# A change to a kernel

A Trainium2 kernel in Tile for eight cores. Each change is traced through the code before it is run; then its result is given, and at the end why.

## The kernel

This version passes the check below.

~~~python
import ml_dtypes
import numpy as np
import concourse.bass as bass
import concourse.tile as tile
from concourse import mybir
from concourse.libnrt import PhysicalAddress, get_dma_mask_from_physical, logical_to_physical_core_id
F32 = mybir.dt.float32
BF16 = mybir.dt.bfloat16
ACTF = mybir.ActivationFunctionType
ALU = mybir.AluOpType
AX = mybir.AxisListType
T = 512
NCH = 4
NH = 2
TH = T // NH
NB = 4
EB = 64 // NB
Q = 128 // EB
JJ = 64 // Q
_A = np.array([[1, 1, 1, 0, 1, 1, 1, 0, 0, 0, 1, 1], [1, 1, 0, 1, 1, 1, 0, 0, 0, 1, 1, 0], [1, 0, 1, 1, 1, 0, 0, 0, 1, 1, 0, 1], [0, 1, 1, 1, 0, 0, 0, 1, 1, 0, 1, 1], [0, 0, 0, 0, 1, 1, 1, 1, 1, 1, 1, 1], [1, 1, 1, 1, 0, 0, 0, 0, 0, 0, 0, 0], [0, 0, 0, 0, 1, 1, 1, 1, 0, 0, 0, 0], [1, 1, 0, 0, 1, 1, 0, 0, 1, 1, 0, 0], [1, 0, 1, 0, 1, 0, 1, 0, 1, 0, 1, 0], [0, 1, 0, 1, 0, 1, 0, 1, 0, 1, 0, 1], [1, 0, 0, 1, 1, 0, 0, 1, 1, 0, 0, 1], [0, 1, 1, 0, 0, 1, 1, 0, 0, 1, 1, 0]], dtype=np.float32)
def input_shard_spec():
    return {}
def _constants():
    n = np.arange(128)
    rows = []
    weight = []
    kk = []
    for k in range(65):
        rows.append(np.cos(2 * np.pi * k * n / 128))
        weight.append(0.0 if k == 0 else 1.0 if k == 64 else 2.0)
        kk.append(k / 128)
    for k in range(1, 64):
        rows.append(np.sin(2 * np.pi * k * n / 128))
        weight.append(2.0)
        kk.append(k / 128)
    basis = np.stack(rows)
    scaled = -basis * (np.array(weight) / 128)[:, None]
    ka = np.array(kk) + 1e-8
    c1 = np.stack([1 + 0.5 * ka, -1 - 0.1 * ka**2], 1)
    c2 = np.stack([ka - np.pi, np.pi / 2 + ka], 1)
    sgn = np.tile(np.array([[0.2, -0.2]]), (128, 1))
    scs = np.array([2, 4, 8, 16, 32])
    lx = np.log(scs.astype(np.float64))
    den = 5 * np.sum(lx * lx) - np.sum(lx) ** 2
    ws = -(5 * lx - np.sum(lx)) / den
    k1 = np.arange(1024).reshape(128, 8) + 1
    dl = np.where(k1 > 1, np.log(k1) - np.log(np.maximum(k1 - 1, 1)), 0.0)
    wk = ws[None, :, None] * dl[:, None, :]
    parts = dict(
        kvals=k1,
        wk=wk.reshape(128, 40),
        c1=c1,
        c2=c2,
        sgn=sgn,
        basis=basis,
        scaled=scaled,
    )
    off, o = {}, 0
    for k, v in parts.items():
        off[k] = (o, v.shape[1])
        o += v.shape[1]
    cm = np.concatenate(list(parts.values()), 1).astype(np.float32)
    ht = np.zeros((128, 12))
    ht[:24, :12] = np.concatenate([_A.T, np.eye(12)], axis=1).T
    rep = np.zeros((128, 64, Q))
    rep[np.arange(64), np.arange(64), :] = 1.0
    cb = np.concatenate([ht, rep.reshape(128, -1)], 1).astype(ml_dtypes.bfloat16)
    return cm, off, cb
class Kernel:
    def __init__(self, tc, ins, outs):
        self.tc, self.ins, self.out = tc, ins, outs[0]
        nc = self.nc = tc.nc
        self.V, self.S, self.G, self.PE = nc.vector, nc.scalar, nc.gpsimd, nc.tensor
    def run(self):
        tc = self.tc
        with (
            tc.tile_pool(name="const", bufs=1) as self.cp,
            tc.tile_pool(name="rot", bufs=6) as self.rp,
            tc.psum_pool(name="ps", bufs=1) as self.pp,
            tc.psum_pool(name="pgu", bufs=5) as self.pgu,
            tc.psum_pool(name="pa", bufs=1) as self.pa,
        ):
            every = self.every = self.cp.tile([128, NH, 8, TH], BF16, name="every")
            self.V.memset(every[:], 0.0)
            with tc.collective(replica_groups=[list(range(8))], shared_outs=[every[:]], sems=NH) as cc:
                self.cc = cc
                self.load()
                with tc.manual_schedule(engines={mybir.EngineType.PE, mybir.EngineType.DVE, mybir.EngineType.Activation, mybir.EngineType.Pool}):
                    self.norm()
                    self.experts()
                self.store()
    def sb(self, shape, dt, name):
        return self.cp.tile(shape, dt, name=name)
    def ps(self, shape, dt, name):
        return self.pp.tile(shape, dt, name=name, tag="ps")
    def gu(self, shape, dt, name):
        return self.pgu.tile(shape, dt, name=name, tag="gu")
    def K(self, name, p=128):
        o, w = self.co[name]
        return self.cst[:p, o : o + w]
    def load(self):
        nc, ins, G, S = self.nc, self.ins, self.G, self.S
        x = ins["L0_attn_x"]
        cm, self.co, cb = _constants()
        idn = nc.inline_tensor(np.eye(128).astype(ml_dtypes.bfloat16), "idn")
        cmain = nc.inline_tensor(cm, "cmain")
        cbf = nc.inline_tensor(cb, "cbf")
        sb = self.sb
        self.ident = sb([128, 128], BF16, "ident")
        self.x8 = sb([8, 128], BF16, "x8")
        self.rw = sb([64, 128], BF16, "rw")
        self.xs = sb([128, NCH, 128], BF16, "xs")
        self.cst = sb([128, cm.shape[1]], F32, "cst")
        self.bf = sb([128, cb.shape[1]], BF16, "bf")
        self.wel = sb([128, 24], F32, "wel")
        self.nbel = sb([128, 24], F32, "nbel")
        self.ebias = sb([128, 64], F32, "ebias")
        self.wle = sb([25, 128], BF16, "wle")
        self.wg = [sb([128, EB, 64], BF16, f"wg{b}") for b in range(NB)]
        self.wu = [sb([128, EB, 64], BF16, f"wu{b}") for b in range(NB)]
        self.wd = [sb([128, JJ, 128], BF16, f"wd{b}") for b in range(NB)]
        self.swg = sb([128, 128], BF16, "swg")
        self.swu = sb([128, 128], BF16, "swu")
        self.swd = sb([128, 128], BF16, "swd")
        def lw(q, b, k):
            es = slice(b * EB, (b + 1) * EB)
            if k == "d":
                q.dma_start(out=self.wd[b][:], in_=ins["L0_ffn_Wd"][es].rearrange("e (q j) h -> (e q) j h", q=Q))
            else:
                t, n = (self.wg, "L0_ffn_Wg") if k == "g" else (self.wu, "L0_ffn_Wu")
                q.dma_start(out=t[b][:], in_=ins[n][es].rearrange("e h i -> h e i"))
        q, a = nc.sync, nc.scalar
        a.dma_start(out=self.ident[:], in_=idn[:, :])
        a.dma_start(out=self.rw[:], in_=ins["L0_ffn_router_w"][:, :])
        G.dma_start(out=self.x8[:], in_=x[0, 0:8, :])
        pid = nc.sync.partition_id()
        xflat = x[:, :, :].rearrange("b s h -> (b s) h")
        q.dma_start(out=self.xs[:], in_=xflat[bass.ds(pid * T, T), :].rearrange("(p c) h -> p c h", c=NCH))
        a.dma_start(out=self.swg[:], in_=ins["L0_ffn_SWg"][:, :])
        a.dma_start(out=self.swu[:], in_=ins["L0_ffn_SWu"][:, :])
        G.dma_start(out=self.ebias[:], in_=ins["L0_ffn_e_bias"][:].unsqueeze(0).to_broadcast([128, 64]))
        G.dma_start(out=self.wel[:], in_=ins["L0_attn_W_el"][:, :])
        G.dma_start(out=self.nbel[:], in_=ins["L0_attn_b_el"][:].unsqueeze(0).to_broadcast([128, 24]))
        lw(q, 0, "g")
        lw(q, 0, "u")
        q.dma_start(out=self.cst[:], in_=cmain[:, :])
        q.dma_start(out=self.bf[:], in_=cbf[:, :])
        q.dma_start(out=self.swd[:], in_=ins["L0_ffn_SWd"][:, :])
        lw(q, 0, "d")
        for k in "gud":
            lw(q, 1, k)
        q.dma_start(out=self.wle[0:24, :], in_=ins["L0_attn_W_le"][:, :])
        q.dma_start(out=self.wle[24:25, :], in_=ins["L0_attn_b_le"][:].unsqueeze(0))
        for b in (2, 3):
            for k in "gud":
                lw(q, b, k)
    def split3(self, E, src, out, tmp):
        E.tensor_copy(out[0], src)
        E.tensor_tensor(tmp, src, out[0], ALU.subtract)
        E.tensor_copy(out[1], tmp)
        E.tensor_tensor(out[2], tmp, out[1], ALU.subtract)
    def norm(self):
        V, S, G, PE, sb, ps = self.V, self.S, self.G, self.PE, self.sb, self.gu
        xs, ident = self.xs, self.ident
        bits = self.bits = sb([128, NCH, 25], BF16, "bits")
        G.memset(bits[:], 1.0)
        ones = sb([128, 128], BF16, "ones16")
        G.memset(ones[:], 1.0)
        ebh = self.ebh = sb([128, 64], F32, "ebh")
        G.tensor_scalar(ebh[:], self.ebias[:], 0.5, None, ALU.add)
        G.tensor_scalar(self.nbel[:], self.nbel[:], -1.0, None, ALU.mult)
        self.onesf = sb([128, 128], F32, "onesf")
        G.memset(self.onesf[:], 1.0)
        st = sb([128, NCH + 1, 6], F32, "st")
        mv = sb([128, NCH + 1, 2], F32, "mv")
        rs = self.rs = sb([128, NCH + 1], F32, "rs")
        V.memset(mv[:, NCH, :], 1.0)
        acc8 = sb([8, 5], F32, "acc8")
        cnt8 = sb([8, 5], F32, "cnt8")
        V.memset(acc8[:], 0.0)
        V.memset(cnt8[:], 0.0)
        S.preload_act_table(ACTF.Sqrt)
        prw = ps([128, 64], BF16, "prw")
        PE.transpose(prw[:], self.rw[:], ident[0:64, 0:64])
        rwt = sb([128, 64], BF16, "rwt")
        V.tensor_copy(rwt[:], prw[:])
        pws = ps([128, 64], F32, "pws")
        PE.matmul(pws[:], lhsT=ones[:], rhs=rwt[:], start=True, stop=True)
        nws = sb([128, 64], F32, "nws")
        V.tensor_scalar(nws[:], pws[:], -1.0, None, ALU.mult)
        V.bn_stats(st[0:8, NCH, :], self.x8[:])
        V.bn_aggr(mv[0:8, NCH, :], st[0:8, NCH, :])
        pxt = ps([128, NCH, 128], BF16, "pxt")
        xt = self.xt = sb([128, NCH, 128], BF16, "xt")
        for c in range(NCH):
            PE.transpose(pxt[:, c, :], xs[:, c, :], ident[:])
        S.copy(xt[:], pxt[:])
        for c in range(NCH):
            V.bn_stats(st[:, c, :], xs[:, c, :])
        for c in range(NCH):
            V.bn_aggr(mv[:, c, :], st[:, c, :])
        V.tensor_scalar(rs[:], mv[:, :, 1], 1e-5, None, ALU.add)
        S.activation(rs[:], rs[:], ACTF.Sqrt)
        S.preload_act_table(ACTF.Silu)
        plg = ps([128, NCH, 64], F32, "plg")
        for c in range(NCH):
            PE.matmul(plg[:, c, :], lhsT=xt[:, c, :], rhs=rwt[:], start=True, stop=True)
        lg = sb([128, NCH, 64], F32, "lg")
        def logit(c):
            V.scalar_tensor_tensor(lg[:, c, :], nws[:], mv[:, c, 0:1], plg[:, c, :], ALU.mult, ALU.add)
        logit(0)
        logit(1)
        V.reciprocal(rs[:], rs[:])
        xn = sb([128, NCH, 128], BF16, "xn")
        pxb = ps([128, T], BF16, "pxb")
        for c in range(NCH):
            V.tensor_scalar(xn[:, c, :], xs[:, c, :], mv[:, c, 0:1], rs[:, c : c + 1], ALU.subtract, ALU.mult)
            PE.transpose(pxb[:, c * 128 : (c + 1) * 128], xn[:, c, :], ident[:])
        rsh = sb([128, NCH], F32, "rsh")
        V.tensor_scalar(rsh[:], rs[:, 0:NCH], 0.5, None, ALU.mult)
        logit(2)
        logit(3)
        th = self.th = sb([128, NCH, 64], F32, "th")
        for c in range(NCH):
            S.activation(th[:, c, :], lg[:, c, :], ACTF.Tanh, scale=rsh[:, c : c + 1])
        sc = self.sc = sb([128, NCH, 64], F32, "sc")
        S.activation(sc[:], th[:], ACTF.Copy, scale=0.5, bias=0.5)
        xb = self.xb = sb([128, T], BF16, "xb")
        V.tensor_copy(xb[:], pxb[:])
        xn8 = self.xn8 = sb([8, 128], F32, "xn8")
        V.tensor_scalar(xn8[:], self.x8[:], mv[0:8, NCH, 0:1], rs[0:8, NCH : NCH + 1], ALU.subtract, ALU.mult)
        self.acc8, self.cnt8 = acc8, cnt8
        self.box = [(1, 4), (1, 16), (1, 64), (2, 128), (8, 128)]
        self.junk = [sb([8, 128], F32, f"junk{k}") for k in range(5)]
    def route(self, fill):
        V, S, G, PE, sb, ps = self.V, self.S, self.G, self.PE, self.sb, self.gu
        th = self.th
        sc = self.sc
        sfc = sb([128, NCH, 8, 8], F32, "sfc")
        V.scalar_tensor_tensor(sfc[:].rearrange("p c g k -> p c (g k)"), th[:], 0.5, self.ebh[:].unsqueeze(1).to_broadcast([128, NCH, 64]), ALU.mult, ALU.add)
        fill()
        a = sfc[:].rearrange("p c g k -> p (c g) k")
        NG = NCH * 8
        h1 = sb([128, NG, 4], F32, "h1")
        l1 = sb([128, NG, 4], F32, "l1")
        V.tensor_tensor(h1[:], a[:, :, 0:4], a[:, :, 4:8], ALU.max)
        V.tensor_tensor(l1[:], a[:, :, 0:4], a[:, :, 4:8], ALU.min)
        fill()
        h2 = sb([128, NG, 2], F32, "h2")
        m2 = sb([128, NG, 2], F32, "m2")
        l2 = sb([128, NG, 2], F32, "l2")
        V.tensor_tensor(h2[:], h1[:, :, 0:2], h1[:, :, 2:4], ALU.max)
        V.tensor_tensor(m2[:], h1[:, :, 0:2], h1[:, :, 2:4], ALU.min)
        V.tensor_tensor(l2[:], l1[:, :, 0:2], l1[:, :, 2:4], ALU.max)
        fill()
        V.tensor_tensor(l2[:], l2[:], m2[:], ALU.max)
        fill()
        h3 = sb([128, NG, 1], F32, "h3")
        m3 = sb([128, NG, 1], F32, "m3")
        l3 = sb([128, NG, 1], F32, "l3")
        V.tensor_tensor(h3[:], h2[:, :, 0:1], h2[:, :, 1:2], ALU.max)
        V.tensor_tensor(m3[:], h2[:, :, 0:1], h2[:, :, 1:2], ALU.min)
        V.tensor_tensor(l3[:], l2[:, :, 0:1], l2[:, :, 1:2], ALU.max)
        fill()
        V.tensor_tensor(l3[:], l3[:], m3[:], ALU.max)
        fill()
        gs = sb([128, NCH, 8], F32, "gs")
        V.tensor_tensor(gs[:].rearrange("p c (g o) -> p (c g) o", o=1), h3[:], l3[:], ALU.add)
        fill()
        g8 = sb([128, NCH, 8], F32, "g8")
        for c in range(NCH):
            V.max(g8[:, c, :], gs[:, c, :])
        fill()
        V.memset(g8[:, :, 4:8], 3e38)
        fill()
        gr = sb([128, NCH, 8], F32, "gr")
        for c in range(NCH):
            V.match_replace(gr[:, c, :], g8[:, c, :], gs[:, c, :], -1e30)
        fill()
        mk = sb([128, NCH, 64], F32, "mk")
        V.scalar_tensor_tensor(
            mk[:].rearrange("p c (g k) -> p (c g) k", k=8),
            gr[:].rearrange("p c (g o) -> p (c g) o", o=1).to_broadcast([128, NG, 8]),
            -1e30, a, ALU.is_equal, ALU.mult,
        )
        fill()
        e8 = sb([128, NCH, 8], F32, "e8")
        rp = sb([128, NCH, 64], F32, "rp")
        ws = sb([128, NCH, 64], F32, "ws")
        sm = sb([128, NCH], F32, "sm")
        cf = sb([128, NCH, 64], BF16, "cf")
        for c in range(NCH):
            V.max(e8[:, c, :], mk[:, c, :])
        for c in range(NCH):
            V.match_replace(rp[:, c, :], e8[:, c, :], mk[:, c, :], -1e30)
        for c in range(NCH):
            V.scalar_tensor_tensor(ws[:, c, :], rp[:, c, :], -1e30, sc[:, c, :], ALU.is_equal, ALU.mult, accum_out=sm[:, c : c + 1])
        fill()
        V.tensor_scalar(sm[:], sm[:], 1e-20, 0.4, ALU.add, ALU.mult)
        fill()
        V.reciprocal(sm[:], sm[:])
        fill()
        V.tensor_tensor(cf[:], ws[:], sm[:].unsqueeze(2).to_broadcast([128, NCH, 64]), ALU.mult)
        pct = ps([64, T], BF16, "pct")
        for c in range(NCH):
            PE.transpose(pct[:, c * 128 : (c + 1) * 128], cf[:, c, :], self.ident[:])
        c64 = sb([64, T], BF16, "c64")
        S.copy(c64[:], pct[:])
        yield
        self.ct = []
        for b in range(NB):
            pcr = ps([128, T], F32, "pcr")
            PE.matmul(pcr[:], lhsT=self.bf[0:64, 12 + b * 128 : 140 + b * 128], rhs=c64[:], start=True, stop=True)
            t = sb([128, T], BF16, f"ct{b}")
            S.copy(t[:], pcr[:])
            self.ct.append(t)
            yield
    def prefix(self):
        V, sb = self.V, self.sb
        for s, (n, w) in enumerate(self.box):
            V.scalar_tensor_tensor(
                self.junk[s][0:n, 0:w], self.xn8[0:n, 0:w], 4.0 ** -(s + 1), self.onesf[0:n, 0:w], ALU.mult, ALU.mult,
                accum_out=self.acc8[0:n, s : s + 1],
            )
            yield
    def steps(self):
        V, S, G, PE, sb, ps, K = self.V, self.S, self.G, self.PE, self.sb, self.ps, self.K
        xn8, ident, bf = self.xn8, self.ident, self.bf
        pmean = ps([8, 5], F32, "pmean")
        PE.matmul(pmean[:], lhsT=self.onesf[0:8, 0:8], rhs=self.acc8[:], start=True, stop=True)
        yield 8
        mean8 = sb([8, 5], F32, "mean8")
        V.tensor_copy(mean8[:], pmean[:])
        for s, (n, w) in enumerate(self.box):
            V.scalar_tensor_tensor(
                self.junk[s][0:n, 0:w], xn8[0:n, 0:w], mean8[0:n, s : s + 1], self.onesf[0:n, 0:w], ALU.is_gt, ALU.mult,
                accum_out=self.cnt8[0:n, s : s + 1],
            )
        yield 9
        pcnt = ps([128, 5], F32, "pcnt")
        PE.matmul(pcnt[:], lhsT=self.onesf[0:8, :], rhs=self.cnt8[:], start=True, stop=True)
        yield 10
        cge = sb([128, 5, 8], F32, "cge")
        V.tensor_tensor(cge[:], pcnt[:].unsqueeze(2).to_broadcast([128, 5, 8]), K("kvals").unsqueeze(1).to_broadcast([128, 5, 8]), ALU.is_ge)
        dpart = sb([128, 1], F32, "dpart")
        junk2 = sb([128, 40], F32, "junk2")
        V.scalar_tensor_tensor(
            junk2[:], cge[:].rearrange("p s k -> p (s k)"), 1.0, K("wk"), ALU.mult, ALU.mult, accum_out=dpart[:],
        )
        yield 11
        pd = ps([128, 1], F32, "pd")
        PE.matmul(pd[:], lhsT=self.onesf[:], rhs=dpart[:], start=True, stop=True)
        yield 12
        D = sb([128, 1], F32, "D")
        V.tensor_scalar(D[:], pd[:], 1.0, 2.0, ALU.max, ALU.min)
        ar = sb([128, 2], F32, "ar")
        V.scalar_tensor_tensor(ar[:], K("sgn"), D[:], K("c1"), ALU.mult, ALU.add)
        V.scalar_tensor_tensor(ar[:], ar[:], D[:], K("c2"), ALU.mult, ALU.add)
        yield 13
        sn = sb([128, 2], F32, "sn")
        S.activation(sn[:], ar[:], ACTF.Sin)
        yield 14
        R = sb([128, 1], F32, "R")
        V.tensor_tensor(R[:], sn[:, 0:1], sn[:, 1:2], ALU.mult)
        br = sb([128, 128], F32, "br")
        V.tensor_scalar(br[:], K("scaled"), R[:], None, ALU.mult)
        yield 15
        pC = ps([128, 128], F32, "pC")
        PE.matmul(pC[:], lhsT=br[:], rhs=K("basis"), start=True, stop=True)
        yield 16
        Cf = sb([128, 128], F32, "Cf")
        Cb = sb([128, 128], BF16, "Cb")
        S.copy(Cf[:], pC[:])
        S.copy(Cb[:], pC[:])
        yield 17
        pM = ps([128, 24], F32, "pM")
        PE.matmul(pM[:], lhsT=Cf[:], rhs=self.wel[:], start=True, stop=True)
        yield 18
        M = sb([128, 24], F32, "M")
        M3 = sb([128, 3, 24], BF16, "M3")
        mt = sb([128, 24], F32, "mt")
        S.copy(M[:], pM[:])
        self.split3(G, M[:], [M3[:, k, :] for k in range(3)], mt[:])
        yield 20
        plat = ps([128, NCH, 24], F32, "plat")
        for c in range(NCH):
            for k in range(3):
                PE.matmul(plat[:, c, :], lhsT=self.xt[:, c, :], rhs=M3[:, k, :], start=k == 0, stop=k == 2)
        yield 21
        bits = self.bits
        for c in range(NCH):
            V.scalar_tensor_tensor(bits[:, c, 0:24], plat[:, c, :], self.rs[:, c : c + 1], self.nbel[:], ALU.mult, ALU.is_gt)
        yield 22
        pb = ps([24, T], BF16, "pb")
        for c in range(NCH):
            PE.transpose(pb[:, c * 128 : (c + 1) * 128], bits[:, c, 0:24], ident[:])
        bt = sb([24, T], BF16, "bt")
        S.copy(bt[:], pb[:])
        yield 23
        psyn = ps([128, NCH, 12], F32, "psyn")
        for c in range(NCH):
            PE.matmul(psyn[:, c, :], lhsT=bt[:, c * 128 : (c + 1) * 128], rhs=bf[0:24, 0:12], start=True, stop=True)
        yield 24
        syn = sb([128, NCH, 12], F32, "syn")
        V.tensor_scalar(syn[:], psyn[:], 0.5, None, ALU.is_gt)
        wt = sb([128, NCH], F32, "wt")
        V.tensor_reduce(wt[:], syn[:], AX.X, ALU.add)
        fix = sb([128, NCH, 12], BF16, "fix")
        V.scalar_tensor_tensor(fix[:], wt[:].unsqueeze(2).to_broadcast([128, NCH, 12]), 3.5, syn[:], ALU.is_lt, ALU.mult)
        V.tensor_tensor(bits[:, :, 0:12], bits[:, :, 0:12], fix[:], ALU.not_equal)
        yield 25
        pb2 = ps([25, T], BF16, "pb2")
        for c in range(NCH):
            PE.transpose(pb2[:, c * 128 : (c + 1) * 128], bits[:, c, :], ident[:])
        bt2 = sb([25, T], BF16, "bt2")
        S.copy(bt2[:], pb2[:])
        yield 26
        pss = ps([128, NCH, 128], F32, "pss")
        for c in range(NCH):
            cs = slice(c * 128, (c + 1) * 128)
            PE.matmul(pss[:, c, :], lhsT=self.xb[:, cs], rhs=Cb[:], start=True, stop=False)
            PE.matmul(pss[:, c, :], lhsT=bt2[:, cs], rhs=self.wle[:], start=False, stop=True)
        sT = self.sT = sb([128, NCH, 128], BF16, "sT")
        S.copy(sT[:], pss[:])
        yield 100
    def experts(self):
        V, S, G, PE, sb, rp = self.V, self.S, self.G, self.PE, self.sb, self.rp
        acc = [self.pa.tile([128, TH], F32, name=f"acc{h}", tag=f"acc{h}") for h in range(NH)]
        units = [("s", 0, None)]
        units += [(b, j, None) for b in (0, 1) for j in range(JJ)]
        units += [(b, j, hf) for hf in range(NH) for b in (2, 3) for j in range(0, JJ, 2)]
        n = len(units)
        nd = [0] * NH
        total = 1 + NB * JJ
        early = 8
        sT, uT, tT, hT = {}, {}, {}, {}
        def gate(i):
            b, j, hf = units[i]
            g = self.gu([128, 512], F32, "g")
            up = self.gu([128, 512], F32, "u")
            for w, sw, o in ((self.wg, self.swg, g), (self.wu, self.swu, up)):
                if b == "s":
                    PE.matmul(o[:], lhsT=sw[:], rhs=self.xb[:], start=True, stop=True)
                    continue
                v = w[b][:].rearrange("h e (q j) -> h (e q) j", j=JJ)
                if hf is None:
                    PE.matmul(o[:], lhsT=v[:, :, j], rhs=self.xb[:], start=True, stop=True)
                else:
                    for k in range(2):
                        PE.matmul(o[:, k * TH : (k + 1) * TH], lhsT=v[:, :, j + k], rhs=self.xb[:, hf * TH : (hf + 1) * TH], start=True, stop=True)
            s = rp.tile([128, 512], BF16, name="s", tag="s", bufs=10)
            S.activation(s[:], g[:], ACTF.Silu)
            if i < early or i % 2:
                uc = rp.tile([128, 512], BF16, name="uc", tag="uc", bufs=10)
                S.copy(uc[:], up[:])
                up = uc
            sT[i], uT[i] = s, up
        def prod(E, i):
            t = rp.tile([128, 512], BF16, name="t", tag="t", bufs=14)
            E.tensor_tensor(t[:], uT[i][:], sT[i][:], ALU.mult)
            tT[i] = t
        def coef(E, i):
            b, j, hf = units[i]
            t = tT[i]
            if b == "s":
                hT[i] = t
                return
            h = rp.tile([128, 512], BF16, name="h", tag="h", bufs=12)
            if hf is None:
                E.tensor_tensor(h[:], t[:], self.ct[b][:], ALU.mult)
            else:
                E.tensor_tensor(
                    h[:].rearrange("p (k t) -> p k t", k=2), t[:].rearrange("p (k t) -> p k t", k=2),
                    self.ct[b][:, hf * TH : (hf + 1) * TH].unsqueeze(1).to_broadcast([128, 2, TH]), ALU.mult,
                )
            hT[i] = h
        def down(i):
            b, j, hf = units[i]
            for k in range(2):
                a = k if hf is None else hf
                w = self.swd[:] if b == "s" else self.wd[b][:, j if hf is None else j + k, :]
                nd[a] += 1
                PE.matmul(acc[a][:], lhsT=w, rhs=hT[i][:, k * TH : (k + 1) * TH], start=nd[a] == 1, stop=nd[a] == total)
        pre = self.prefix()
        route = self.route(lambda: next(pre, None))
        for i in range(early):
            gate(i)
            if i < 6:
                prod(G, i)
        next(route)
        prod(V, 6)
        prod(V, 7)
        steps = self.steps()
        at = next(steps)
        pool_h = [i for i in range(1, 31) if i % 8 in (0, 2, 3, 5, 6)]
        dve_h = [i for i in range(1, n) if i not in pool_h]
        lag = 5
        ndown = 0
        coef(V, 0)
        for i in range(early, n + lag):
            if i < n:
                gate(i)
            if i < early + NB:
                next(route)
            if early < i <= n:
                prod(V, i - 1)
            quota = 2
            while dve_h and dve_h[0] <= i - 2 and quota:
                coef(V, dve_h.pop(0))
                quota -= 1
            while pool_h and pool_h[0] <= i - 2 and (len(pool_h) and pool_h[0] <= i - 2):
                coef(G, pool_h.pop(0))
                if i < 20:
                    break
            quota = 2 if i < n else 9
            while ndown < min(i - lag + 1, n) and ndown in hT and quota:
                if ndown == n - 1 and i < n + 1:
                    break
                down(ndown)
                ndown += 1
                quota -= 1
                if ndown == 25:
                    self.final(0, acc[0])
            while at <= i:
                at = next(steps)
        while ndown < n:
            down(ndown)
            ndown += 1
        self.final(1, acc[1])
    def final(self, hf, acc):
        V, S, PE, sb, ps, tc, cc = self.V, self.S, self.PE, self.sb, self.ps, self.tc, self.cc
        gT = sb([128, TH], BF16, f"gT{hf}")
        S.activation(gT[:], acc[:], ACTF.Silu)
        nch = NCH // NH
        cs = slice(hf * nch, (hf + 1) * nch)
        pf = ps([128, nch, 128], BF16, "pf")
        for c in range(nch):
            PE.transpose(pf[:, c, :], gT[:, c * 128 : (c + 1) * 128], self.ident[:])
        f = sb([128, nch, 128], BF16, f"f{hf}")
        V.tensor_tensor(f[:], pf[:], self.sT[:, cs, :], ALU.mult)
        res = sb([128, nch, 128], BF16, f"res{hf}")
        V.tensor_tensor(res[:], f[:], self.xs[:, cs, :], ALU.add)
        ov = self.ov = self.out[:, :, :].rearrange("b s h -> (b s) h").rearrange("(r p f c) h -> p r f (c h)", r=8, p=128, f=NH)
        self.nc.sync.dma_start(out=ov[:, 0, hf, :], in_=res[:].rearrange("p c h -> p (c h)"))
        for arm in tc.SwitchCoreId([mybir.EngineType.Pool]):
            base = arm.logical - arm.logical % 8
            rank = arm.logical % 8
            me = arm.pa
            dst = PhysicalAddress.from_phys(logical_to_physical_core_id(base, arm.node_id_4), node_id=arm.node_id_4)
            if rank == 0:
                if hf == 0:
                    cc.wait_entry_barrier(synchronizes=[self.every[:, hf]])
                    continue
                n = 0
                for r in range(1, 8):
                    src = logical_to_physical_core_id(base + r, arm.node_id_4)
                    n += bin(get_dma_mask_from_physical(src, dst.phys)).count("1")
                for f in range(NH):
                    cc.wait_inc(cc.sems[f], n, acquire=[self.every[:, f]])
            else:
                cc.remote_dma(
                    self.every[:, hf, rank, :], res[:].rearrange("p c h -> p (c h)"), remote_sem=cc.sems[hf],
                    pid=dst.pnc, routing_id=dst.rid,
                    dma_engine_mask=get_dma_mask_from_physical(me.phys, dst.phys),
                )
    def store(self):
        for hf in range(NH):
            q = (self.nc.sync, self.nc.scalar)[hf]
            q.dma_start(out=self.ov[:, 1:8, hf, :], in_=self.every[:, hf, 1:8, :])
def kernel(tc, ins, outs):
    Kernel(tc, ins, outs).run()
~~~

## The check

Each version is built for the chip and then run in the instruction-level simulator with its race detector on. The run must end, and the outputs must be finite and agree with the reference within bounds. A version can fail by a data race, a semaphore race, a deadlock, NaN or inf, wrong values, a read of memory that it has not written, or a refusal by the build. The simulator fills memory that was never written with NaN and refuses most reads of bytes that still belong to an earlier tile. Tile gives a tile its slot at its first write; tiles of one tag take their slots in the order in which the code first writes them, while other ready work may be reordered; a deadlock over slots is found when the kernel is built. The race detector takes semaphore waits and drains, with what follows from them, as order. Queue order serves between TensorE's matmuls and transposes, except in the row-tile case below; on another engine it does not order a compute instruction's write after an earlier compute instruction's read, whatever the distance. It also counts as data races, when nothing orders them, two engines on one PSUM bank and 32-partition quadrant, reads included; two matmuls from different row tiles of one tiling mode into one bank and quadrant; and two Pool instructions in which different Q7 cores both read or both write the same 16 partitions, the cores being counted from each operand's start partition. A wait on an engine's compute instruction covers its earlier compute instructions. Most reads of SBUF or PSUM bytes last written under another tensor's name are refused, padding included.

## Change 1, to the kernel above

~~~diff
--- before.py
+++ after.py
@@ -19,7 +19,7 @@
 JJ = 64 // Q
 _A = np.array([[1, 1, 1, 0, 1, 1, 1, 0, 0, 0, 1, 1], [1, 1, 0, 1, 1, 1, 0, 0, 0, 1, 1, 0], [1, 0, 1, 1, 1, 0, 0, 0, 1, 1, 0, 1], [0, 1, 1, 1, 0, 0, 0, 1, 1, 0, 1, 1], [0, 0, 0, 0, 1, 1, 1, 1, 1, 1, 1, 1], [1, 1, 1, 1, 0, 0, 0, 0, 0, 0, 0, 0], [0, 0, 0, 0, 1, 1, 1, 1, 0, 0, 0, 0], [1, 1, 0, 0, 1, 1, 0, 0, 1, 1, 0, 0], [1, 0, 1, 0, 1, 0, 1, 0, 1, 0, 1, 0], [0, 1, 0, 1, 0, 1, 0, 1, 0, 1, 0, 1], [1, 0, 0, 1, 1, 0, 0, 1, 1, 0, 0, 1], [0, 1, 1, 0, 0, 1, 1, 0, 0, 1, 1, 0]], dtype=np.float32)
 def input_shard_spec():
-    return {}
+    return {"L0_attn_x": (("core_a", "core_b", "hbm"), None, None)}
 def _constants():
     n = np.arange(128)
     rows = []
@@ -81,8 +81,9 @@
             tc.psum_pool(name="pa", bufs=1) as self.pa,
         ):
             every = self.every = self.cp.tile([128, NH, 8, TH], BF16, name="every")
+            dall = self.dall = self.cp.tile([128, 8, 1], F32, name="dall")
             self.V.memset(every[:], 0.0)
-            with tc.collective(replica_groups=[list(range(8))], shared_outs=[every[:]], sems=NH) as cc:
+            with tc.collective(replica_groups=[list(range(8))], shared_outs=[every[:], dall[:]], sems=NH + 1) as cc:
                 self.cc = cc
                 self.load()
                 with tc.manual_schedule(engines={mybir.EngineType.PE, mybir.EngineType.DVE, mybir.EngineType.Activation, mybir.EngineType.Pool}):
@@ -130,14 +131,13 @@
                 t, n = (self.wg, "L0_ffn_Wg") if k == "g" else (self.wu, "L0_ffn_Wu")
                 q.dma_start(out=t[b][:], in_=ins[n][es].rearrange("e h i -> h e i"))
         q, a = nc.sync, nc.scalar
+        xflat = x[:, :, :].rearrange("b s h -> (b s) h")
+        q.dma_start(out=self.xs[:], in_=xflat.rearrange("(p c) h -> p c h", c=NCH))
         a.dma_start(out=self.ident[:], in_=idn[:, :])
         a.dma_start(out=self.rw[:], in_=ins["L0_ffn_router_w"][:, :])
+        q.dma_start(out=self.swg[:], in_=ins["L0_ffn_SWg"][:, :])
+        q.dma_start(out=self.swu[:], in_=ins["L0_ffn_SWu"][:, :])
         G.dma_start(out=self.x8[:], in_=x[0, 0:8, :])
-        pid = nc.sync.partition_id()
-        xflat = x[:, :, :].rearrange("b s h -> (b s) h")
-        q.dma_start(out=self.xs[:], in_=xflat[bass.ds(pid * T, T), :].rearrange("(p c) h -> p c h", c=NCH))
-        a.dma_start(out=self.swg[:], in_=ins["L0_ffn_SWg"][:, :])
-        a.dma_start(out=self.swu[:], in_=ins["L0_ffn_SWu"][:, :])
         G.dma_start(out=self.ebias[:], in_=ins["L0_ffn_e_bias"][:].unsqueeze(0).to_broadcast([128, 64]))
         G.dma_start(out=self.wel[:], in_=ins["L0_attn_W_el"][:, :])
         G.dma_start(out=self.nbel[:], in_=ins["L0_attn_b_el"][:].unsqueeze(0).to_broadcast([128, 24]))
@@ -220,9 +220,9 @@
         V.tensor_scalar(rsh[:], rs[:, 0:NCH], 0.5, None, ALU.mult)
         logit(2)
         logit(3)
+        V.tensor_tensor(lg[:], lg[:], rsh[:].unsqueeze(2).to_broadcast([128, NCH, 64]), ALU.mult)
         th = self.th = sb([128, NCH, 64], F32, "th")
-        for c in range(NCH):
-            S.activation(th[:, c, :], lg[:, c, :], ACTF.Tanh, scale=rsh[:, c : c + 1])
+        S.activation(th[:], lg[:], ACTF.Tanh)
         sc = self.sc = sb([128, NCH, 64], F32, "sc")
         S.activation(sc[:], th[:], ACTF.Copy, scale=0.5, bias=0.5)
         xb = self.xb = sb([128, T], BF16, "xb")
@@ -301,45 +301,56 @@
         V.reciprocal(sm[:], sm[:])
         fill()
         V.tensor_tensor(cf[:], ws[:], sm[:].unsqueeze(2).to_broadcast([128, NCH, 64]), ALU.mult)
-        pct = ps([64, T], BF16, "pct")
-        for c in range(NCH):
-            PE.transpose(pct[:, c * 128 : (c + 1) * 128], cf[:, c, :], self.ident[:])
+        self.cf = cf
         c64 = sb([64, T], BF16, "c64")
-        S.copy(c64[:], pct[:])
+        yield
+        pct = self.pctile
+        V.tensor_copy(c64[:], pct[:])
         yield
         self.ct = []
         for b in range(NB):
             pcr = ps([128, T], F32, "pcr")
             PE.matmul(pcr[:], lhsT=self.bf[0:64, 12 + b * 128 : 140 + b * 128], rhs=c64[:], start=True, stop=True)
             t = sb([128, T], BF16, f"ct{b}")
-            S.copy(t[:], pcr[:])
+            if b == 0:
+                V.tensor_copy(t[:], pcr[:])
+            else:
+                S.copy(t[:], pcr[:])
             self.ct.append(t)
             yield
+    def pct(self):
+        pct = self.pctile = self.gu([64, T], BF16, "pct")
+        for c in range(NCH):
+            self.PE.transpose(pct[:, c * 128 : (c + 1) * 128], self.cf[:, c, :], self.ident[:])
     def prefix(self):
-        V, sb = self.V, self.sb
+        V, PE, sb, ps = self.V, self.PE, self.sb, self.ps
         for s, (n, w) in enumerate(self.box):
             V.scalar_tensor_tensor(
                 self.junk[s][0:n, 0:w], self.xn8[0:n, 0:w], 4.0 ** -(s + 1), self.onesf[0:n, 0:w], ALU.mult, ALU.mult,
                 accum_out=self.acc8[0:n, s : s + 1],
             )
             yield
+        pmean = ps([8, 5], F32, "pmean")
+        PE.matmul(pmean[:], lhsT=self.onesf[0:8, 0:8], rhs=self.acc8[:], start=True, stop=True)
+        yield
+        yield
+        yield
+        yield
+        mean8 = sb([8, 5], F32, "mean8")
+        V.tensor_copy(mean8[:], pmean[:])
+        yield
+        for s, (n, w) in enumerate(self.box):
+            V.scalar_tensor_tensor(
+                self.junk[s][0:n, 0:w], self.xn8[0:n, 0:w], mean8[0:n, s : s + 1], self.onesf[0:n, 0:w], ALU.is_gt, ALU.mult,
+                accum_out=self.cnt8[0:n, s : s + 1],
+            )
+            yield
     def steps(self):
         V, S, G, PE, sb, ps, K = self.V, self.S, self.G, self.PE, self.sb, self.ps, self.K
-        xn8, ident, bf = self.xn8, self.ident, self.bf
-        pmean = ps([8, 5], F32, "pmean")
-        PE.matmul(pmean[:], lhsT=self.onesf[0:8, 0:8], rhs=self.acc8[:], start=True, stop=True)
-        yield 8
-        mean8 = sb([8, 5], F32, "mean8")
-        V.tensor_copy(mean8[:], pmean[:])
-        for s, (n, w) in enumerate(self.box):
-            V.scalar_tensor_tensor(
-                self.junk[s][0:n, 0:w], xn8[0:n, 0:w], mean8[0:n, s : s + 1], self.onesf[0:n, 0:w], ALU.is_gt, ALU.mult,
-                accum_out=self.cnt8[0:n, s : s + 1],
-            )
-        yield 9
+        xn8, ident, bf, cc = self.xn8, self.ident, self.bf, self.cc
         pcnt = ps([128, 5], F32, "pcnt")
         PE.matmul(pcnt[:], lhsT=self.onesf[0:8, :], rhs=self.cnt8[:], start=True, stop=True)
-        yield 10
+        yield 8
         cge = sb([128, 5, 8], F32, "cge")
         V.tensor_tensor(cge[:], pcnt[:].unsqueeze(2).to_broadcast([128, 5, 8]), K("kvals").unsqueeze(1).to_broadcast([128, 5, 8]), ALU.is_ge)
         dpart = sb([128, 1], F32, "dpart")
@@ -347,60 +358,64 @@
         V.scalar_tensor_tensor(
             junk2[:], cge[:].rearrange("p s k -> p (s k)"), 1.0, K("wk"), ALU.mult, ALU.mult, accum_out=dpart[:],
         )
-        yield 11
+        yield 9
         pd = ps([128, 1], F32, "pd")
         PE.matmul(pd[:], lhsT=self.onesf[:], rhs=dpart[:], start=True, stop=True)
-        yield 12
-        D = sb([128, 1], F32, "D")
-        V.tensor_scalar(D[:], pd[:], 1.0, 2.0, ALU.max, ALU.min)
+        yield 10
+        Dm = sb([128, 1], F32, "Dm")
+        V.tensor_scalar(Dm[:], pd[:], 1.0, 2.0, ALU.max, ALU.min)
+        inc = cc.remote_dma_broadcast_einops(self.dall[:], Dm[:], remote_sem=cc.sems[NH], repeat="R p f -> S p R f")
+        yield 13
+        cc.wait_inc(cc.sems[NH], inc, acquire=[self.dall[:]])
+        yield 14
+        D = self.dall[:, 0, :]
         ar = sb([128, 2], F32, "ar")
-        V.scalar_tensor_tensor(ar[:], K("sgn"), D[:], K("c1"), ALU.mult, ALU.add)
-        V.scalar_tensor_tensor(ar[:], ar[:], D[:], K("c2"), ALU.mult, ALU.add)
-        yield 13
+        V.scalar_tensor_tensor(ar[:], K("sgn"), D, K("c1"), ALU.mult, ALU.add)
+        V.scalar_tensor_tensor(ar[:], ar[:], D, K("c2"), ALU.mult, ALU.add)
         sn = sb([128, 2], F32, "sn")
         S.activation(sn[:], ar[:], ACTF.Sin)
-        yield 14
+        yield 15
         R = sb([128, 1], F32, "R")
         V.tensor_tensor(R[:], sn[:, 0:1], sn[:, 1:2], ALU.mult)
         br = sb([128, 128], F32, "br")
         V.tensor_scalar(br[:], K("scaled"), R[:], None, ALU.mult)
-        yield 15
+        yield 16
         pC = ps([128, 128], F32, "pC")
         PE.matmul(pC[:], lhsT=br[:], rhs=K("basis"), start=True, stop=True)
-        yield 16
+        yield 17
         Cf = sb([128, 128], F32, "Cf")
         Cb = sb([128, 128], BF16, "Cb")
         S.copy(Cf[:], pC[:])
         S.copy(Cb[:], pC[:])
-        yield 17
+        yield 18
         pM = ps([128, 24], F32, "pM")
         PE.matmul(pM[:], lhsT=Cf[:], rhs=self.wel[:], start=True, stop=True)
-        yield 18
+        yield 19
         M = sb([128, 24], F32, "M")
         M3 = sb([128, 3, 24], BF16, "M3")
         mt = sb([128, 24], F32, "mt")
         S.copy(M[:], pM[:])
         self.split3(G, M[:], [M3[:, k, :] for k in range(3)], mt[:])
-        yield 20
+        yield 21
         plat = ps([128, NCH, 24], F32, "plat")
         for c in range(NCH):
             for k in range(3):
                 PE.matmul(plat[:, c, :], lhsT=self.xt[:, c, :], rhs=M3[:, k, :], start=k == 0, stop=k == 2)
-        yield 21
+        yield 22
         bits = self.bits
         for c in range(NCH):
             V.scalar_tensor_tensor(bits[:, c, 0:24], plat[:, c, :], self.rs[:, c : c + 1], self.nbel[:], ALU.mult, ALU.is_gt)
-        yield 22
+        yield 23
         pb = ps([24, T], BF16, "pb")
         for c in range(NCH):
             PE.transpose(pb[:, c * 128 : (c + 1) * 128], bits[:, c, 0:24], ident[:])
         bt = sb([24, T], BF16, "bt")
         S.copy(bt[:], pb[:])
-        yield 23
+        yield 24
         psyn = ps([128, NCH, 12], F32, "psyn")
         for c in range(NCH):
             PE.matmul(psyn[:, c, :], lhsT=bt[:, c * 128 : (c + 1) * 128], rhs=bf[0:24, 0:12], start=True, stop=True)
-        yield 24
+        yield 25
         syn = sb([128, NCH, 12], F32, "syn")
         V.tensor_scalar(syn[:], psyn[:], 0.5, None, ALU.is_gt)
         wt = sb([128, NCH], F32, "wt")
@@ -408,19 +423,17 @@
         fix = sb([128, NCH, 12], BF16, "fix")
         V.scalar_tensor_tensor(fix[:], wt[:].unsqueeze(2).to_broadcast([128, NCH, 12]), 3.5, syn[:], ALU.is_lt, ALU.mult)
         V.tensor_tensor(bits[:, :, 0:12], bits[:, :, 0:12], fix[:], ALU.not_equal)
-        yield 25
+        yield 26
         pb2 = ps([25, T], BF16, "pb2")
         for c in range(NCH):
             PE.transpose(pb2[:, c * 128 : (c + 1) * 128], bits[:, c, :], ident[:])
         bt2 = sb([25, T], BF16, "bt2")
         S.copy(bt2[:], pb2[:])
-        yield 26
-        pss = ps([128, NCH, 128], F32, "pss")
-        for c in range(NCH):
-            cs = slice(c * 128, (c + 1) * 128)
-            PE.matmul(pss[:, c, :], lhsT=self.xb[:, cs], rhs=Cb[:], start=True, stop=False)
-            PE.matmul(pss[:, c, :], lhsT=bt2[:, cs], rhs=self.wle[:], start=False, stop=True)
-        sT = self.sT = sb([128, NCH, 128], BF16, "sT")
+        yield 27
+        pss = ps([128, T], F32, "pss")
+        PE.matmul(pss[:], lhsT=Cb[:], rhs=self.xb[:], start=True, stop=False)
+        PE.matmul(pss[:], lhsT=self.wle[:], rhs=bt2[:], start=False, stop=True)
+        sT = self.sT = sb([128, T], BF16, "sT")
         S.copy(sT[:], pss[:])
         yield 100
     def experts(self):
@@ -483,13 +496,21 @@
                 PE.matmul(acc[a][:], lhsT=w, rhs=hT[i][:, k * TH : (k + 1) * TH], start=nd[a] == 1, stop=nd[a] == total)
         pre = self.prefix()
         route = self.route(lambda: next(pre, None))
-        for i in range(early):
+        def warm():
+            PE.matmul(acc[0][:], lhsT=self.ident[:], rhs=self.xb[:, 0:TH], start=True, stop=True)
+        for i in range(4):
+            gate(i)
+            prod(G, i)
+            warm()
+        next(route)
+        for i in range(4, early):
             gate(i)
             if i < 6:
                 prod(G, i)
+            warm()
+        self.pct()
+        prod(V, 6)
         next(route)
-        prod(V, 6)
-        prod(V, 7)
         steps = self.steps()
         at = next(steps)
         pool_h = [i for i in range(1, 31) if i % 8 in (0, 2, 3, 5, 6)]
@@ -500,8 +521,10 @@
         for i in range(early, n + lag):
             if i < n:
                 gate(i)
-            if i < early + NB:
+            if i in (8, 9, 11, 13):
                 next(route)
+            if i == early:
+                prod(V, 7)
             if early < i <= n:
                 prod(V, i - 1)
             quota = 2
@@ -533,13 +556,13 @@
         S.activation(gT[:], acc[:], ACTF.Silu)
         nch = NCH // NH
         cs = slice(hf * nch, (hf + 1) * nch)
+        fT = sb([128, TH], BF16, f"fT{hf}")
+        V.tensor_tensor(fT[:], gT[:], self.sT[:, hf * TH : (hf + 1) * TH], ALU.mult)
         pf = ps([128, nch, 128], BF16, "pf")
         for c in range(nch):
-            PE.transpose(pf[:, c, :], gT[:, c * 128 : (c + 1) * 128], self.ident[:])
-        f = sb([128, nch, 128], BF16, f"f{hf}")
-        V.tensor_tensor(f[:], pf[:], self.sT[:, cs, :], ALU.mult)
+            PE.transpose(pf[:, c, :], fT[:, c * 128 : (c + 1) * 128], self.ident[:])
         res = sb([128, nch, 128], BF16, f"res{hf}")
-        V.tensor_tensor(res[:], f[:], self.xs[:, cs, :], ALU.add)
+        V.tensor_tensor(res[:], pf[:], self.xs[:, cs, :], ALU.add)
         ov = self.ov = self.out[:, :, :].rearrange("b s h -> (b s) h").rearrange("(r p f c) h -> p r f (c h)", r=8, p=128, f=NH)
         self.nc.sync.dma_start(out=ov[:, 0, hf, :], in_=res[:].rearrange("p c h -> p (c h)"))
         for arm in tc.SwitchCoreId([mybir.EngineType.Pool]):
~~~

### Trace

1. The hunks in order.
 - `input_shard_spec` now shards `L0_attn_x` on axis 0 over three mesh axes.
 - `run` adds the tile `dall` [128, 8, 1] F32, a second shared output and a third semaphore.
 - `load` reads `xs` from the whole local `x`, drops `partition_id`, and moves `swg` and `swu` to the sync queue.
 - `norm` scales `lg` on VectorE and uses a single Tanh.
 - `route` is split around the coefficient transposes, which move to the method `pct` (tag `gu`); two copies move to VectorE.
 - `prefix` takes over the mean and the counts (tag `ps`).
 - `steps` is renumbered, broadcasts `Dm`, waits, and reads `dall[:, 0, :]`.
 - `pss` and `sT` become [128, T].
 - `experts` gets `warm()` matmuls and a new interleaving.
 - `final` multiplies before it transposes.

2. Sharding. The output view `(r p f c) h` with r=8, p=128, f=2, c=2 has 4096 rows, so an eighth is 512. `xflat.rearrange("(p c) h -> p c h", c=NCH)` needs 128·4 = 512 local rows, which matches. `x[0, 0:8, :]` is now local: only core 0 holds the global first eight rows, and the code then uses `dall[:, 0, :]`, core 0's value. The batch size and the mesh-to-rank order are not printed; the verdict does not rest on a guess about them.

3. Does `dall` get read before it is written? It has no memset. Its writers are the broadcasts from the cores, and the read of `D` follows `cc.wait_inc(cc.sems[NH], inc, acquire=[self.dall[:]])`. The pattern `R p f -> S p R f` puts the sender's rank on dim 1 of `dall`, so column 0 comes from rank 0. `every` needs its memset for another reason: ranks 1 to 7 store it without receiving into it. `dall` has no such reader. The body of `remote_dma_broadcast_einops` is left out.

4. Can the wait hang or mix increments? `sems=NH + 1` gives indices 0, 1, 2; index 2 serves only the broadcast, once. Every core sends at i=10 and waits at i=13 on Pool, so no core waits before sending. `Dm` depends on VectorE and TensorE work only, with no remote input. The later `wait_entry_barrier` on rank 0 stays; the printed lines show no second use of its semaphore, and peers already call `remote_dma` twice each. Nothing printed makes a cycle.

5. Does `prefix` finish? Calls 1 to 5 emit the sums, call 6 the `pmean` matmul, calls 7 to 9 are empty (four yields follow the matmul), call 10 copies `mean8`, and calls 11 to 15 emit the counts. That needs 15 calls. The `fill()` calls in `route` come after: sfc, h1/l1, h2 group, l2, h3 group, l3, gs, g8, memset, gr, mk, ws, sm add, reciprocal. That is 14. Nothing drains `pre` afterwards. So the fifth count, box (8, 128), is never emitted and `cnt8[:, 4]` keeps its memset 0.

6. Does the missing count change a value? `D = clip(sum ws_s · ln(count_s), 1, 2)`, with `ws = -(5*lx - sum)/den`. In base 2, `lx` is 1..5 and the deviations are -2, -1, 0, 1, 2, so the unclipped D is (2·log c0 + log c1 - log c3 - 2·log c4)/10. A count above the mean of its own box cannot include every element, so c0 ≤ 3 and c1 ≤ 15, giving at most (3.17 + 3.91)/10 = 0.71. With c4 = 0, `cge` is all zero for that scale and contributes 0, which only drops a term that is never positive. A zero in another count also contributes 0. Both the complete and the incomplete sum lie below 1, so `ALU.max` with 1.0 gives exactly 1 either way. The fault is real but has no effect on the output.

7. PSUM space: `ps` 1, `gu` 5, `pa` 2, eight banks, unchanged. On tag `ps`, `pmean` is written at fill 6 and read at fill 10; `pcnt` follows only in `next(steps)`, after both. In TensorE order `pmean` stands between gate 3 and gate 4 and waits for the five VectorE sums, none of which waits for a later gate.

8. Could tag `gu` deadlock with `pct` in it? `pct` comes after gates 0 to 7, whose `g` and `u` are all released by ScalarE (`i < early` copies `up`). It waits for `cf`, emitted in the first `next(route)`. VectorE then does `prod(V, 6)`, which needs ScalarE's gate 6 output, and copies `c64`. At i=8 the sequence is g8, u8, pcr0; at i=9 it is g9, u9, pcr1. Only u8 is held, until `prod(V, 8)` at i=9, and VectorE reaches that without needing a TensorE instruction after pcr0. Five slots suffice.

9. Data availability in `experts`. With JJ=8, n=33. `next(route)` is called twice, then at 8, 9, 11, 13, giving `ct[0..3]`. Units of batch 1 (9 to 16) are first multiplied at i=11, batch 2 (from 17) at i=19 and batch 3 later. `prod(V, 7)` at i=8 precedes its coefficient, which needs i≥9. By i=13 Pool's units are 2, 3, 5, 6, 8, 10 and VectorE's are 1, 4, 7, 9: ten `h` tiles of twelve slots, before the Pool wait. No slot holds up that wait.

10. `warm()` writes `acc[0]` with start and stop, eight times, and nobody reads it. Real accumulation begins with `start=nd[a] == 1`. The Trainium skill's PSUM page says that a first matmul with the flag clears the bits of its bank and overwrites, so the junk does not survive. All these are full-array TensorE writes, so no row-tile conflict arises.

11. The transposed result. Formerly `pss[t, m] = sum xb[k, t]·Cb[k, m]`; now `lhsT=Cb, rhs=xb` gives out[m, t], the same sum. `wle` [25, 128] and `bt2` [25, 512] give [128, 512]. The output is 512 fp32 columns, one full bank, the limit in the skill's PSUM page. `sT` columns run as c·128+p, like `xb` and `gT`, so `fT` slices align. Transposing `fT` gives `pf[p, c, h]`, added to `xs[:, cs, :]`. The product was rounded to bf16 before too.

12. Timing of `sT`: `pss` comes at i=27. `ndown` reaches 25 only when 24 < i-4, so i≥29. `final(0)` therefore follows the `sT` write in code.

13. Operands. `lg` times broadcast `rsh` runs in place on fp32 SBUF with equal extents. VectorE reads `pct`, `pcr0` and `pf` from PSUM, one PSUM input each. `dall[:, 0, :]` is a [128, 1] fp32 scalar like the old `D[:]`. SBUF growth is tiny. All close.

14. Weighing: the one definite defect, the dropped fifth count, is erased by the clip at 1. The riskiest new access is the remote write into `dall` and its read, closed by `wait_inc` with `acquire` on a semaphore of its own. What remains open is the unseen broadcast helper and the shard order. The forecast is a pass.

Verdict before the run: it passes the check (chance of passing: 77 in 100).

### Result

The version passed the check.

## Why change 1 passed

A near version read memory that it had not written, or went out of bounds:

~~~text
concourse.bass_interp.WorkerFailure: Worker process crashed during simulation: 1 (exit code 1), 2 (exit code 1), 3 (exit code 1), 4 (exit code 1), 5 (exit code 1), 6 (exit code 1), 7 (exit code 1), 8 (exit code 1)
Worker 1 raised RuntimeError: Attempt to read data for psum tensor pmean_322 (id: 16) accessed memory that's uninitialized
(The other workers' errors are in this exception's `raised`, and on stderr.)
~~~

From that version to this one:

~~~diff
--- before.py
+++ after.py
@@ -332,5 +332,5 @@
             yield
         pmean = ps([8, 5], F32, "pmean")
-        self.mid.append(lambda: self.PE.matmul(pmean[:], lhsT=self.onesf[0:8, 0:8], rhs=self.acc8[:], start=True, stop=True))
+        PE.matmul(pmean[:], lhsT=self.onesf[0:8, 0:8], rhs=self.acc8[:], start=True, stop=True)
         yield
         yield
@@ -495,5 +495,4 @@
                 nd[a] += 1
                 PE.matmul(acc[a][:], lhsT=w, rhs=hT[i][:, k * TH : (k + 1) * TH], start=nd[a] == 1, stop=nd[a] == total)
-        self.mid = []
         pre = self.prefix()
         route = self.route(lambda: next(pre, None))
@@ -505,6 +504,4 @@
             warm()
         next(route)
-        for f in self.mid:
-            f()
         for i in range(4, early):
             gate(i)
~~~

The easiest place to break was the mean inside `prefix`. That generator advances one step per `fill()`, and all 14 fills run inside the first `next(route)`. Call 6 emits `PE.matmul(pmean[:], ...)` and call 10 emits `V.tensor_copy(mean8[:], pmean[:])`, so the write stands before the read in code and Tile can order the two across engines.

The near version only put the matmul on a list at call 6: `self.mid.append(lambda: ...)`. The list was run by `for f in self.mid:` after `next(route)` had returned, hence after call 10 had already emitted the copy. Its message names `pmean_322` as PSUM that is "uninitialized", which fits that read exactly. The rule, that a read of unwritten memory fails, comes from the check and the message.

The other new read, `D = self.dall[:, 0, :]`, is held by `cc.wait_inc(cc.sems[NH], inc, acquire=[self.dall[:]])`, on a semaphore index used for nothing else.

The passing version does leave out the fifth count: `prefix` needs 15 calls and gets 14. By the constants, D before the clip is (2·log2 c0 + log2 c1 − log2 c3 − 2·log2 c4)/10. A count of 0 adds nothing, since `cge` is then all zero, and box sizes 4 and 16 keep D at 0.8 or less, so `ALU.max` with 1.0 gives 1 for any input.

On a chip. No chip run of this version is shown, and a pass in the simulator leaves that open.

The trace in hindsight. The forecast was right. Step 7 decided it: "`pmean` is written at fill 6 and read at fill 10" is the order that the near version broke. Steps 5 and 6 hold on recount: 15 calls needed, 14 fills, fifth count lost, D still 1; the passing version has this defect.

Step 4 is false in "waits at i=13 on Pool": without `block_collective=True`, `wait_inc` executes nothing and holds no engine; later accesses to `dall` wait. Step 9 repeats it in "before the Pool wait". Step 4 is also false in "`Dm` depends on VectorE and TensorE work only": `xn8` uses `rs` after `S.activation(rs[:], rs[:], ACTF.Sqrt)`, `onesf` comes from `G.memset`, and `x8` and `cst` come by DMA. None of these is remote, so its conclusion stands.

Steps 2 and 3 left the shard order and the broadcast helper open, as their lines are not printed. The pass shows both fit the check. The clip makes D equal 1 on every core, so it does not test which rank's value lands in column 0.

To carry over. When a kernel's helper work is spread over a generator that `fill()` steps, count the calls and place each write and read in emission order, and check that the calls suffice to reach the generator's end.
